# A change to a kernel

A Trainium2 kernel in Tile for eight cores. Each change is traced through the code before it is run; then its result is given, and at the end why.

## The inputs

From the reference program:

~~~python
kernel_name = 'mk_early_fusion_d1_tok_img1024_r4_722d51'
~~~

The reference program's inputs, by name, type and shape, before any split over the cores:

~~~text
x: bfloat16 [8, 256, 64, 2]
txt: bfloat16 [8, 128, 256]
L0_tok_log_dt: bfloat16 [256]
L0_tok_inv_A_real: bfloat16 [256, 64]
L0_tok_A_imag: bfloat16 [256, 64]
L0_tok_B_ri: bfloat16 [256, 64, 2]
L0_attn_W_ret: bfloat16 [256, 256]
L0_attn_b_ret: bfloat16 [256]
L0_attn_ln1_scale: bfloat16 [256]
L0_attn_ln1_bias: bfloat16 [256]
L0_attn_W1: bfloat16 [256, 1024]
L0_attn_b1: bfloat16 [1024]
L0_attn_W2: bfloat16 [1024, 256]
L0_attn_b2: bfloat16 [256]
L0_attn_ln2_scale: bfloat16 [256]
L0_attn_ln2_bias: bfloat16 [256]
L0_ffn_gate_w: bfloat16 [8, 256]
L0_ffn_we_gate: bfloat16 [8, 256, 256]
L0_ffn_we_up: bfloat16 [8, 256, 256]
L0_ffn_we_down: bfloat16 [8, 256, 256]
L0_ffn_ws_gate: bfloat16 [512, 256]
L0_ffn_ws_up: bfloat16 [512, 256]
L0_ffn_ws_down: bfloat16 [256, 512]
~~~

## The kernel

This version passes the check below.

~~~python
import math
import ml_dtypes
import numpy as np
import concourse.bass as bass
from concourse import mybir
from concourse.replica_groups import get_dma_mask_from_physical, logical_to_physical_core_id
from concourse.libnrt import CoreAddress
BF = mybir.dt.bfloat16
F32 = mybir.dt.float32
U32 = mybir.dt.uint32
ALU = mybir.AluOpType
ACT = mybir.ActivationFunctionType
EPS = 1e-5
CAP = 960
def input_shard_spec():
    ax = ("core_a", "core_b", "hbm")
    return {
        "x": (None, ax, None, None),
        "txt": (ax, None, None),
        "L0_tok_log_dt": (ax,),
        "L0_tok_inv_A_real": (ax, None),
        "L0_tok_A_imag": (ax, None),
        "L0_tok_B_ri": (ax, None, None),
    }
def _consts():
    s = np.arange(128)
    td = np.where(s[:, None] <= s[None, :], 2.0 ** -(s[None, :] - s[:, None] + 2.0), 0.0)
    to = 2.0 ** -(128.0 + s[None, :] - s[:, None] + 2.0)
    tri = (s[:, None] < s[None, :]).astype(np.float64)
    lt = np.zeros((8, 8, 128))
    for pid in range(8):
        lt[:pid, pid, :] = 1.0
    c = np.concatenate([td, to, tri], axis=1)
    return c.astype(ml_dtypes.bfloat16), lt.reshape(8, 1024).astype(ml_dtypes.bfloat16)
def _peer(arm, rank):
    node = arm.pa.node_id
    logical = arm.logical - arm.logical % 8 + rank
    phys = logical_to_physical_core_id(logical, node)
    to = CoreAddress.from_physical(phys)
    mask = get_dma_mask_from_physical(arm.pa.phys, phys)
    return to.rid, to.pnc, mask
def _split_masks(arm):
    peers = [_peer(arm, c) for c in range(8)]
    far = [c for c in range(8) if peers[c][2] != 0xFFFF]
    near = [c for c in range(8) if peers[c][2] == 0xFFFF]
    out = {}
    used = 0
    if far:
        bits = [b for b in range(16) if peers[far[0]][2] >> b & 1]
        n = len(bits) // len(far)
        for k, c in enumerate(far):
            m = sum(1 << b for b in bits[k * n : (k + 1) * n])
            out[c] = m
            used |= m
    bits = [b for b in range(16) if not used >> b & 1]
    n = len(bits) // len(near)
    for k, c in enumerate(near):
        out[c] = sum(1 << b for b in bits[k * n : (k + 1) * n])
    return peers, out
def kernel(tc, ins, outs):
    nc = tc.nc
    out = outs[0]
    V, S, P, T, SY = nc.vector, nc.scalar, nc.gpsimd, nc.tensor, nc.sync
    pid = nc.vector.partition_id()
    import contextlib
    ET = mybir.EngineType
    st = contextlib.ExitStack()
    with st:
        cp = st.enter_context(tc.sbuf_pool(name="cp", bufs=1))
        wk = st.enter_context(tc.sbuf_pool(name="wk", bufs=2))
        ps = st.enter_context(tc.psum_pool(name="ps", bufs=1))
        def trp():
            return ps.tile([128, 8, 128], BF, name="tr", tag="tr", bufs=2)
        def pb():
            return ps.tile([128, 512], F32, name="pb", tag="pb", bufs=5)
        wmt = ps.tile([128, 512], F32, name="wmt", tag="wm", bufs=1)
        Hd = cp.tile([128, 2, 256], BF, name="Hd")
        CN = cp.tile([8, 24], BF, name="CN")
        O0 = cp.tile([128, 3, 8, 256], BF, name="O0")
        cc = st.enter_context(
            tc.collective(replica_groups=[list(range(8))], shared_outs=[Hd[:], CN[:], O0[:]], sems=6)
        )
        st.enter_context(tc.manual_schedule(engines={ET.PE, ET.Activation, ET.DVE, ET.Pool, ET.SP}))
        ident = cp.tile([128, 128], BF, name="ident")
        P.memset(ident[:], 0.0)
        P.affine_select(
            out=ident[:], in_=ident[:], pattern=[[-1, 128]], compare_op=ALU.not_equal,
            fill=1.0, base=0, channel_multiplier=1,
        )
        P0 = cp.tile([32, 256], BF, name="P0")
        ld = cp.tile([32, 1], BF, name="ld")
        xt = cp.tile([128, 2, 128], BF, name="xt")
        scr = cp.tile([128, 4], F32, name="scr")
        V.memset(scr[:], 0.0)
        SY.dma_start(out=ld[:], in_=ins["L0_tok_log_dt"][:].unsqueeze(1))
        S.dma_start(out=P0[:, 0:64], in_=ins["L0_tok_inv_A_real"][:, :])
        S.activation(scr[:, 0:1], scr[:, 1:2], ACT.Exp)
        SY.dma_start(out=P0[:, 64:128], in_=ins["L0_tok_A_imag"][:, :])
        SY.dma_start(
            out=xt[:],
            in_=ins["x"][:, :, :, :].flatten().rearrange("(k p f) -> p k f", k=2, p=128),
        )
        SY.dma_start(out=P0[:, 128:256], in_=ins["L0_tok_B_ri"][:, :, :].rearrange("h n r -> h (n r)"))
        wgn = cp.tile([128, 20, 256], BF, name="wgn")
        wun = cp.tile([128, 20, 256], BF, name="wun")
        wdn = cp.tile([128, 2, 8, 256], BF, name="wdn")
        wsdn = cp.tile([128, 2, 512], BF, name="wsdn")
        txt = cp.tile([128, 256], BF, name="txt")
        wret = cp.tile([128, 2, 256], BF, name="wret")
        c1, c2 = _consts()
        cdram = nc.inline_tensor(c1, name="ktab")
        cdram2 = nc.inline_tensor(c2, name="kltt")
        tab = cp.tile([128, 384], BF, name="tab")
        ltt = cp.tile([8, 1024], BF, name="ltt")
        td, to, tri = tab[:, 0:128], tab[:, 128:256], tab[:, 256:384]
        rowz = cp.tile([128, 512], BF, name="rowz")
        T12 = cp.tile([12, 128], BF, name="T12")
        gb2 = cp.tile([128, 2, 256], BF, name="gb2")
        w1 = cp.tile([128, 2, 1024], BF, name="w1")
        w2 = cp.tile([128, 8, 256], BF, name="w2")
        gwn = cp.tile([8, 256], BF, name="gwn")
        P.memset(rowz[:], 0.0)
        ones = cp.tile([128, 128], BF, name="ones")
        P.memset(ones[:], 1.0)
        mhalf = cp.tile([128, 2], F32, name="mhalf")
        P.memset(mhalf[:], -0.5)
        iota8 = cp.tile([128, 8], F32, name="iota8")
        P.iota(iota8[:], [[1, 8]], base=0, channel_multiplier=0, allow_small_or_imprecise_dtypes=True)
        Z = cp.tile([128, 2, 41, 16], F32, name="Z")
        P.memset(Z[:, 0, 8, :], 1.0)
        P.memset(Z[:, 1, 8, :], 0.0)
        P.memset(O0[:].rearrange("p t r f -> p (t r f)").bitcast(F32), 0.0)
        def load_gu(nm, t, half):
            SY.dma_start(
                out=t[:, 4 + 8 * half : 12 + 8 * half, :],
                in_=ins["L0_ffn_we_" + nm][4 * half : 4 * half + 4, :, :]
                .rearrange("e i h -> (e i) h").rearrange("(b p) h -> p b h", p=128),
            )
        for sh, t in (("ws_gate", wgn), ("ws_up", wun)):
            SY.dma_start(out=t[:, 0:4, :], in_=ins["L0_ffn_" + sh][:, :].rearrange("(b p) h -> p b h", p=128))
        SY.dma_start(out=txt[:], in_=ins["txt"][0, :, :])
        load_gu("gate", wgn, 0)
        load_gu("up", wun, 0)
        SY.dma_start(out=T12[0:8, :], in_=ins["L0_attn_b1"][:].rearrange("(k p) -> k p", p=128))
        SY.dma_start(out=T12[8:10, :], in_=ins["L0_attn_ln1_scale"][:].rearrange("(k p) -> k p", p=128))
        SY.dma_start(out=T12[10:12, :], in_=ins["L0_attn_ln1_bias"][:].rearrange("(k p) -> k p", p=128))
        SY.dma_start(out=rowz[0:1, 0:256], in_=ins["L0_attn_b_ret"][:].unsqueeze(0))
        SY.dma_start(out=rowz[0:1, 256:512], in_=ins["L0_attn_b2"][:].unsqueeze(0))
        SY.dma_start(out=wret[:], in_=ins["L0_attn_W_ret"][:, :].rearrange("(k p) f -> p k f", p=128))
        SY.dma_start(out=tab[:], in_=cdram[:, :])
        load_gu("gate", wgn, 1)
        load_gu("up", wun, 1)
        SY.dma_start(out=w1[:], in_=ins["L0_attn_W1"][:, :].rearrange("(k p) f -> p k f", p=128))
        SY.dma_start(out=gb2[:, 0, :], in_=ins["L0_attn_ln2_scale"][:].partition_broadcast(128))
        SY.dma_start(out=gb2[:, 1, :], in_=ins["L0_attn_ln2_bias"][:].partition_broadcast(128))
        SY.dma_start(out=gwn[:], in_=ins["L0_ffn_gate_w"][:, :])
        SY.dma_start(out=ltt[:], in_=cdram2[:, :])
        SY.dma_start(out=wsdn[:], in_=ins["L0_ffn_ws_down"][:, :].rearrange("(k p) i -> p k i", p=128))
        SY.dma_start(out=w2[:], in_=ins["L0_attn_W2"][:, :].rearrange("(k p) f -> p k f", p=128))
        wgT = cp.tile([128, 20, 2, 128], BF, name="wgT")
        wuT = cp.tile([128, 20, 2, 128], BF, name="wuT")
        wdT = cp.tile([128, 20, 2, 128], BF, name="wdT")
        def down_src(b, hc):
            if b < 4:
                return wsdn[:, hc, b * 128 : b * 128 + 128]
            e, ic = (b - 4) // 2, (b - 4) % 2
            return wdn[:, hc, e, ic * 128 : ic * 128 + 128]
        def wtrans(dst, b0, src_of):
            tp = trp()
            for j in range(8):
                b, hc = b0 + j // 2, j % 2
                T.transpose(tp[:, j, :], src_of(b, hc), ident[:])
            for q in range(2):
                S.copy(
                    dst[:, b0 + 2 * q : b0 + 2 * q + 2].rearrange("p b k i -> p (b k i)"),
                    tp[:, 4 * q : 4 * q + 4, :].rearrange("p j i -> p (j i)"),
                )
        work = []
        for b0 in range(0, 20, 4):
            work.append((wgT, b0, lambda b, hc: wgn[:, b, hc * 128 : hc * 128 + 128]))
            work.append((wuT, b0, lambda b, hc: wun[:, b, hc * 128 : hc * 128 + 128]))
        for b0 in range(0, 20, 4):
            work.append((wdT, b0, down_src))
        def warm(n):
            for _ in range(n):
                T.matmul(wmt[:, 256:384], lhsT=ident[:], rhs=ident[:], start=True, stop=True)
        def fill(n=1):
            for _ in range(n):
                if work:
                    wtrans(*work.pop(0))
        Pps, Pp2 = pb(), pb()
        Pe = Pps[:, 0:32].rearrange("p (q h) -> p q h", q=2)
        Pb = Pp2[:, 0:48].rearrange("p (q h) -> p q h", q=3)
        ldb = ld[:, 0:1].to_broadcast([32, 64])
        def move(dst, l, hb, start=True, stop=True):
            T.matmul(
                dst[hb * 64 : hb * 64 + 64], lhsT=l, rhs=ident[0:32, hb * 16 : hb * 16 + 16], start=start, stop=stop
            )
        for hb in range(2):
            move(Pe[:, 0, :], ldb, hb, stop=False)
            move(Pe[:, 0, :], P0[:, 0:64], hb, start=False)
            move(Pe[:, 1, :], ldb, hb)
        for hb in range(2):
            move(Pb[:, 0, :], P0[:, 64:128], hb)
        for hb in range(2):
            move(Pb[:, 1, :], P0[:, 128::2], hb)
            move(Pb[:, 2, :], P0[:, 129::2], hb)
        Cps = pb()
        Cq = Cps[:, 0:256].rearrange("p (r c h) -> p r c h", r=2, c=8)
        idv = ident[:].rearrange("p (c h) -> p c h", c=4)
        for k in range(2):
            for hb in range(2):
                for r in range(2):
                    T.matmul(
                        Cq[hb * 64 : hb * 64 + 64, r, 4 * k : 4 * k + 4, :],
                        lhsT=xt[:, k, r::2], rhs=idv[:, :, hb * 16 : hb * 16 + 16],
                        start=True, stop=True,
                    )
        Ex = cp.tile([128, 2, 16], F32, name="Ex")
        S.activation(Ex[:], Pe, ACT.Exp)
        S.activation(scr[:, 0:1], scr[:, 1:2], ACT.Gelu_apprx_tanh)
        sm = cp.tile([128, 8, 16], F32, name="sm")
        wi, s1, e4, den, nr, rd = (sm[:, i, :] for i in range(6))
        q_ = Ex[:, 0, :]
        V.tensor_tensor(wi, Ex[:, 1, :], Pb[:, 0, :], ALU.mult)
        V.scalar_tensor_tensor(s1, q_, 0.25, q_, ALU.mult, ALU.mult)
        V.scalar_tensor_tensor(e4, wi, 0.25, wi, ALU.mult, ALU.mult)
        V.tensor_tensor(e4, e4, s1, ALU.add)
        V.scalar_tensor_tensor(den, q_, 1.0, e4, ALU.add, ALU.add)
        V.tensor_scalar(nr, e4, -1.0, 1.0, ALU.mult, ALU.add)
        V.reciprocal(rd, den)
        V.tensor_tensor(Z[:, 0, 9, :], nr, rd, ALU.mult)
        V.tensor_tensor(Z[:, 1, 9, :], wi, rd, ALU.mult)
        V.tensor_scalar(Z[:, :, 0, :], Pb[:, 1:3, :], 2.0, 0.0, ALU.mult, ALU.add)
        Crep = cp.tile([128, 2, 16, 8, 8], BF, name="Crep")
        for r in range(2):
            S.copy(
                Crep[:, r], Cq[:, r].rearrange("p c h -> p h c").unsqueeze(3).to_broadcast([128, 16, 8, 8])
            )
        H1 = 12
        def cmul(dst, src, pw, m, tag, to=None):
            for eng, h0, h1, nm in ((V, 0, H1, "v"), (P, H1, 16, "p")):
                n = h1 - h0
                t = wk.tile([128, 2, 2, m, n], F32, name="cm" + nm + tag, tag="cm" + nm + tag, bufs=1)
                eng.tensor_tensor(
                    t[:],
                    Z[:, :, src, h0:h1].unsqueeze(1).to_broadcast([128, 2, 2, m, n]),
                    Z[:, :, pw, h0:h1].unsqueeze(2).unsqueeze(3).to_broadcast([128, 2, 2, m, n]),
                    ALU.mult,
                )
                o = [
                    Z[:, r, dst, h0:h1] if to is None else to[:, r, h0:h1, dst].rearrange("p h m -> p m h")
                    for r in range(2)
                ]
                eng.tensor_tensor(o[0], t[:, 0, 0], t[:, 1, 1], ALU.subtract)
                eng.tensor_tensor(o[1], t[:, 0, 1], t[:, 1, 0], ALU.add)
        Ub = cp.tile([128, 3, 16, 32], BF, name="Ub")
        def ubcopy(k):
            for j, (ri, sg) in enumerate(((0, 1.0), (0, -1.0), (1, -1.0))):
                S.activation(
                    Ub[:, j, :, 16 * k : 16 * k + 16],
                    Z[:, ri, 8 + 16 * k : 24 + 16 * k, :].rearrange("p b h -> p h b"),
                    ACT.Copy, scale=sg,
                )
        for m in (1, 2, 4, 8):
            cmul(slice(9 + m, 9 + 2 * m), slice(9, 9 + m), 8 + m, m, "u%d" % m)
        fill(2)
        ubcopy(0)
        cmul(slice(25, 41), slice(9, 25), 24, 16, "u16")
        fill(1)
        ubcopy(1)
        cmul(slice(1, 3), slice(0, 41, 40), 40, 2, "w1")
        cmul(slice(2, 5), slice(0, 3), 2, 3, "w2")
        BWb = cp.tile([128, 2, 16, 8], BF, name="BWb")
        S.copy(BWb[:, :, :, 0:4], Z[:, :, 0:4, :].rearrange("p r a h -> p r h a"))
        cmul(slice(4, 8), slice(0, 4), 4, 4, "w3", to=BWb)
        Sb = cp.tile([64, 32, 32], BF, name="Sb")
        Gp = cp.tile([128, 2, 2, 16, 8, 8], BF, name="Gp")
        fill(1)
        Kps = [[pb(), pb()] for _ in range(2)]
        for hq in range(4):
            hs = slice(hq * 4, hq * 4 + 4)
            for cr in range(2):
                V.tensor_tensor(
                    Gp[:, cr, :, hs],
                    Crep[:, cr, hs].unsqueeze(1).to_broadcast([128, 2, 4, 8, 8]),
                    BWb[:, :, hs, :].unsqueeze(3).to_broadcast([128, 2, 4, 8, 8]),
                    ALU.mult,
                )
            for h0 in range(hq * 4, hq * 4 + 4, 2):
                for k, (cr, br, u) in enumerate(((0, 0, 0), (0, 1, 2), (1, 0, 2), (1, 1, 1))):
                    for h in (h0, h0 + 1):
                        for hb in range(2):
                            pr = slice(hb * 64, hb * 64 + 64)
                            T.matmul(
                                Kps[hq // 2][hb][h % 2 * 64 : h % 2 * 64 + 64, (h % 8) // 2 * 32 : (h % 8) // 2 * 32 + 32],
                                lhsT=Gp[pr, cr, br, h].rearrange("p c a -> p (c a)"),
                                rhs=Ub[pr, u, h, :],
                                start=(k == 0), stop=(k == 3),
                            )
        for hh in range(2):
            for par in range(2):
                for hb, eng in ((0, S.copy), (1, V.tensor_copy)):
                    eng(
                        Sb[:, :, hb * 16 + hh * 8 + par : hb * 16 + hh * 8 + 8 : 2],
                        Kps[hh][hb][par * 64 : par * 64 + 64, 0:128].rearrange("p (h b) -> p b h", b=32),
                    )
        Hs = cp.tile([64, 4, 256], BF, name="Hs")
        V.transpose(Hs[:].rearrange("p c (a b) -> p b (c a)", b=32), Sb[:])
        V.memset(wdn[:, :, 0, 0:1], 0.0)
        for hc in range(2):
            SY.dma_start(
                out=wdn[:, hc, :, :],
                in_=ins["L0_ffn_we_down"][:, hc * 128 : hc * 128 + 128, :].rearrange("e p i -> p e i"),
            )
        mv = {k: cp.tile([128, 3, 2], F32, name="mv" + k) for k in "abcd"}
        rs = {k: cp.tile([128, 3], F32, name="rs" + k) for k in "abcd"}
        def stats(src, k, t):
            bs = wk.tile([128, 6], F32, name="bs", tag="bs", bufs=3)
            V.bn_stats(bs[:], src)
            V.bn_aggr(mv[k][:, t, :], bs[:])
            V.tensor_scalar(rs[k][:, t : t + 1], mv[k][:, t, 1:2], EPS, 0.0, ALU.add, ALU.add)
            P.tensor_tensor(rs[k][:, t : t + 1], rs[k][:, t : t + 1], mhalf[:, 0:1], ALU.pow)
        def norm(dst, s, k, t):
            V.tensor_scalar(dst, s, mv[k][:, t, 0:1], rs[k][:, t : t + 1], ALU.subtract, ALU.mult)
        xn = [cp.tile([128, 256], BF, name="xn%d" % t) for t in range(3)]
        fill(3)
        for arm in tc.SwitchCoreId([ET.Pool], n=128):
            peers, masks = _split_masks(arm)
            r = arm.logical % 8
            tr = []
            for c in range(8):
                rid, pnc, _ = peers[c]
                tr.append(
                    bass.RemoteDMATransfer(
                        dma_engine_mask=masks[c],
                        srcs=[Hs[(c // 4) * 32 : (c // 4) * 32 + 32, c % 4, :]],
                        dsts=[
                            bass.Dst(
                                Hd[(r % 4) * 32 : (r % 4) * 32 + 32, r // 4, :],
                                rid=rid, pnc=pnc, write_sem=cc.sems[0].sem,
                            )
                        ],
                    )
                )
            cc.remote_dma_fused(tr)
        th = [cp.tile([128, 256], BF, name="th%d" % t) for t in range(3)]
        hp = [cp.tile([128, 256], F32, name="hp%d" % t) for t in range(3)]
        src = [Hd[:, 0, :], Hd[:, 1, :], txt[:]]
        def transp2(s):
            tp = trp()
            for k in range(2):
                T.transpose(tp[:, k, :], s[:, k * 128 : k * 128 + 128], ident[:])
            return tp
        def ret_gate(t, tp):
            xT = wk.tile([128, 2, 128], BF, name="xT", tag="xT")
            S.copy(xT[:], tp[:, 0:2, :])
            sp = pb()
            T.matmul(sp[:, 0:256], lhsT=ones[:], rhs=rowz[:, 0:256], start=True, stop=False)
            for k in range(2):
                T.matmul(sp[:, 0:256], lhsT=xT[:, k, :], rhs=wret[:, k, :], start=False, stop=(k == 1))
            S.activation(th[t][:], sp[:, 0:256], ACT.Tanh, scale=0.5)
        stats(txt[:], "a", 2)
        norm(xn[2][:], txt[:], "a", 2)
        pt = pb()
        T.matmul(pt[:, 0:12], lhsT=T12[:], rhs=ident[0:12, 0:12], start=True, stop=True)
        fb = cp.tile([128, 12], F32, name="fb")
        S.copy(fb[:], pt[:, 0:12])
        ret_gate(2, transp2(xn[2][:]))
        gwT = cp.tile([128, 2, 8], BF, name="gwT")
        tpg = trp()
        for hc in range(2):
            T.transpose(tpg[:, hc, 0:8], gwn[:, hc * 128 : hc * 128 + 128], ident[0:8, 0:8])
        S.copy(gwT[:], tpg[:, 0:2, 0:8])
        P.tensor_tensor(hp[2][:], src[2], gb2[:, 1, :], ALU.add)
        rp = [pb() for _ in range(3)]
        T.matmul(rp[2][:, 0:256], lhsT=ident[:], rhs=xn[2][:], start=True, stop=False)
        T.matmul(rp[2][:, 0:256], lhsT=td, rhs=th[2][:], start=False, stop=False)
        warm(6)
        cc.wait_inc(cc.sems[0], 16, acquire=[Hd[:]])
        stats(src[0], "a", 0)
        stats(src[1], "a", 1)
        norm(xn[0][:], src[0], "a", 0)
        norm(xn[1][:], src[1], "a", 1)
        tp = [transp2(xn[0][:])]
        tp.append(transp2(xn[1][:]))
        xT = [wk.tile([128, 2, 128], BF, name="xT", tag="xT") for _ in range(2)]
        sp = [pb() for _ in range(2)]
        for t in range(2):
            S.copy(xT[t][:], tp[t][:, 0:2, :])
        for t in range(2):
            T.matmul(sp[t][:, 0:256], lhsT=ones[:], rhs=rowz[:, 0:256], start=True, stop=False)
            for k in range(2):
                T.matmul(sp[t][:, 0:256], lhsT=xT[t][:, k, :], rhs=wret[:, k, :], start=False, stop=(k == 1))
            S.activation(th[t][:], sp[t][:, 0:256], ACT.Tanh, scale=0.5)
            T.matmul(rp[t][:, 0:256], lhsT=ident[:], rhs=xn[t][:], start=True, stop=False)
        T.matmul(rp[0][:, 0:256], lhsT=td, rhs=th[0][:], start=False, stop=True)
        T.matmul(rp[1][:, 0:256], lhsT=to, rhs=th[0][:], start=False, stop=False)
        warm(2)
        T.matmul(rp[1][:, 0:256], lhsT=td, rhs=th[1][:], start=False, stop=True)
        T.matmul(rp[2][:, 0:256], lhsT=to, rhs=th[1][:], start=False, stop=True)
        fill(1)
        warm(6)
        z = [wk.tile([128, 256], BF, name="z%d" % t, tag="z%d" % t) for t in range(3)]
        hT = cp.tile([128, 2, 384], BF, name="hT")
        def to_hT(t):
            tp = transp2(z[t][:])
            for k in range(2):
                o = hT[:, k, t * 128 : t * 128 + 128]
                if t == 0:
                    S.activation(
                        o, tp[:, k, :], ACT.Identity, scale=fb[:, 8 + k : 9 + k], bias=fb[:, 10 + k : 11 + k]
                    )
                else:
                    V.tensor_scalar(
                        o, tp[:, k, :], fb[:, 8 + k : 9 + k], fb[:, 10 + k : 11 + k], ALU.mult, ALU.add
                    )
        stats(rp[0][:, 0:256], "b", 0)
        stats(rp[1][:, 0:256], "b", 1)
        norm(z[0][:], rp[0][:, 0:256], "b", 0)
        to_hT(0)
        norm(z[1][:], rp[1][:, 0:256], "b", 1)
        warm(8)
        stats(rp[2][:, 0:256], "b", 2)
        to_hT(1)
        norm(z[2][:], rp[2][:, 0:256], "b", 2)
        fill(2)
        for t in range(2):
            P.tensor_tensor(hp[t][:], src[t], gb2[:, 1, :], ALU.add)
        ge = cp.tile([128, 8, 384], BF, name="ge")
        def ffn1(c0, n):
            for f2 in range(4):
                fp = pb()
                for j in range(2):
                    f = f2 * 2 + j
                    for k in range(2):
                        T.matmul(
                            fp[:, j * 256 : j * 256 + n], lhsT=w1[:, k, f * 128 : f * 128 + 128],
                            rhs=hT[:, k, c0 : c0 + n], start=(k == 0), stop=(k == 1),
                        )
                for j in range(2):
                    f = f2 * 2 + j
                    S.activation(
                        ge[:, f, c0 : c0 + n], fp[:, j * 256 : j * 256 + n], ACT.Gelu_apprx_tanh,
                        bias=fb[:, f : f + 1],
                    )
        to_hT(2)
        ffn1(0, 256)
        ffn1(256, 128)
        op = [None] * 3
        def ffn2(t):
            op[t] = pb()
            o = op[t]
            T.matmul(o[:, 0:256], lhsT=ones[:], rhs=rowz[:, 256:512], start=True, stop=False)
            for k in range(2):
                T.matmul(
                    o[:, k * 128 : k * 128 + 128], lhsT=hT[:, k, t * 128 : t * 128 + 128], rhs=ident[:],
                    start=False, stop=False,
                )
            for f in range(8):
                T.matmul(
                    o[:, 0:256], lhsT=ge[:, f, t * 128 : t * 128 + 128], rhs=w2[:, f, :], start=False, stop=(f == 7)
                )
        ffn2(0)
        S.activation(scr[:, 2:3], scr[:, 1:2], ACT.Silu)
        ffn2(1)
        ffn2(2)
        fill(2)
        x3T = cp.tile([128, 2, 384], BF, name="x3T")
        h2 = cp.tile([128, 3, 256], F32, name="h2")
        x3 = [cp.tile([128, 256], BF, name="x3%d" % t) for t in range(3)]
        lgp = [None] * 3
        lgs = cp.tile([128, 3, 8], F32, name="lgs")
        mx = cp.tile([128, 3, 8], F32, name="mx")
        ix = cp.tile([128, 3, 8], U32, name="ix")
        u1 = [wk.tile([128, 256], F32, name="u1", tag="u1") for _ in range(3)]
        def ln2_u(t):
            V.scalar_tensor_tensor(
                u1[t][:], op[t][:, 0:256], mv["c"][:, t, 0:1], gb2[:, 0, :], ALU.subtract, ALU.mult
            )
        def ln2_h(t):
            V.scalar_tensor_tensor(h2[:, t, :], u1[t][:], rs["c"][:, t : t + 1], hp[t][:], ALU.mult, ALU.add)
            stats(h2[:, t, :], "d", t)
        def ln3(t):
            norm(x3[t][:], h2[:, t, :], "d", t)
            tp = transp2(x3[t][:])
            S.copy(x3T[:, :, t * 128 : t * 128 + 128], tp[:, 0:2, :])
            lgp[t] = pb()
            for k in range(2):
                T.matmul(
                    lgp[t][:, 0:8], lhsT=x3T[:, k, t * 128 : t * 128 + 128], rhs=gwT[:, k, :],
                    start=(k == 0), stop=(k == 1),
                )
        def top2(t):
            V.tensor_copy(lgs[:, t, :], lgp[t][:, 0:8])
            V.max(mx[:, t, :], lgs[:, t, :])
            V.max_index(ix[:, t, :], mx[:, t, :], lgs[:, t, :])
        act = cp.tile([128, 20, 384], BF, name="act")
        raw = cp.tile([128, 16, 384], BF, name="raw")
        cB = cp.tile([128, 8, 384], BF, name="cB")
        pend = {}
        def gu_mm(b, c0=0, n=384):
            gp, up = pb(), pb()
            for w, o in ((wgT, gp), (wuT, up)):
                for k in range(2):
                    T.matmul(
                        o[:, 0:n], lhsT=w[:, b, k, :], rhs=x3T[:, k, c0 : c0 + n], start=(k == 0), stop=(k == 1)
                    )
            sg = wk.tile([128, 384], BF, name="sg", tag="sg", bufs=4)
            S.activation(sg[:, 0:n], gp[:, 0:n], ACT.Silu)
            pend[b] = (up, sg)
        def gu_dve(b, dst, n=384):
            up, sg = pend.pop(b)
            V.tensor_tensor(dst, up[:, 0:n], sg[:, 0:n], ALU.mult)
        def gu_block(b, dst, c0=0, n=384):
            gu_mm(b, c0, n)
            gu_dve(b, dst, n)
        def ln2_a(t):
            stats(op[t][:, 0:256], "c", t)
        NB = 8
        def gu_tile(b, t):
            o = pb()
            c = t * 128
            for q, w in enumerate((wgT, wuT)):
                for k in range(2):
                    T.matmul(
                        o[:, q * 128 : q * 128 + 128], lhsT=w[:, b, k, :], rhs=x3T[:, k, c : c + 128],
                        start=(k == 0), stop=(k == 1),
                    )
            sg = wk.tile([128, 128], BF, name="sgt", tag="sgt", bufs=6)
            S.activation(sg[:], o[:, 0:128], ACT.Silu)
            pend[b, t] = (o, sg)
        def gu_tile_dve(b, t):
            o, sg = pend.pop((b, t))
            dst = act[:, b, t * 128 : t * 128 + 128] if b < 4 else raw[:, b - 4, t * 128 : t * 128 + 128]
            V.tensor_tensor(dst, o[:, 128:256], sg[:], ALU.mult)
        ln2_a(0)
        ln2_u(0)
        ln2_h(0)
        ln2_a(1)
        ln2_u(1)
        warm(6)
        ln3(0)
        ln2_h(1)
        ln2_a(2)
        for b in range(0, 3):
            gu_tile(b, 0)
        ln2_u(2)
        fill(1)
        ln3(1)
        top2(0)
        ln2_h(2)
        for b in range(0, 3):
            gu_tile_dve(b, 0)
        for b in range(3, 6):
            gu_tile(b, 0)
        ln3(2)
        for b in range(3, 6):
            gu_tile_dve(b, 0)
        for b in range(6, NB):
            gu_tile(b, 0)
            gu_tile_dve(b, 0)
        top2(1)
        top2(2)
        ixf = cp.tile([128, 3, 2], F32, name="ixf")
        V.tensor_copy(ixf[:], ix[:, :, 0:2])
        m0 = cp.tile([128, 3, 8], F32, name="m0")
        m1 = cp.tile([128, 3, 8], F32, name="m1")
        mk = cp.tile([128, 3, 8], BF, name="mk")
        io = iota8[:].unsqueeze(1).to_broadcast([128, 3, 8])
        V.tensor_tensor(m0[:], io, ixf[:, :, 0:1].to_broadcast([128, 3, 8]), ALU.is_equal)
        V.tensor_tensor(m1[:], io, ixf[:, :, 1:2].to_broadcast([128, 3, 8]), ALU.is_equal)
        V.tensor_tensor(mk[:], m0[:], m1[:], ALU.add)
        dl = cp.tile([128, 3, 8], F32, name="dl")
        V.tensor_tensor(dl[:], lgs[:], mx[:, :, 0:1].to_broadcast([128, 3, 8]), ALU.subtract)
        tnh = cp.tile([128, 3, 8], F32, name="tnh")
        S.activation(tnh[:], dl[:], ACT.Tanh, scale=0.5)
        for b in range(NB):
            gu_tile(b, 1)
            gu_tile_dve(b, 1)
        cps = pb()
        T.matmul(cps[:, 0:24], lhsT=ones[:], rhs=mk[:].rearrange("p t e -> p (t e)"), start=True, stop=True)
        cnt = cp.tile([1, 24], BF, name="cnt")
        V.tensor_copy(cnt[:], cps[0:1, 0:24])
        inc = cc.remote_dma_broadcast_einops(CN[:], cnt[:], remote_sem=cc.sems[1], repeat="R p c -> S (R p) c")
        cc.wait_inc(cc.sems[1], inc, acquire=[CN[:]])
        fill(20)
        for b in range(NB):
            gu_tile(b, 2)
            gu_tile_dve(b, 2)
        ex = cp.tile([128, 3, 8], F32, name="ex")
        ed = cp.tile([128, 3, 8], F32, name="ed")
        V.tensor_scalar(ed[:], tnh[:], -1.0, 1.0, ALU.mult, ALU.add)
        V.reciprocal(ed[:], ed[:])
        V.scalar_tensor_tensor(
            ex[:].rearrange("p t e -> p (t e)"), tnh[:].rearrange("p t e -> p (t e)"), 1.0,
            ed[:].rearrange("p t e -> p (t e)"), ALU.add, ALU.mult,
        )
        sme = cp.tile([128, 3], F32, name="sme")
        V.tensor_reduce(sme[:], ex[:], mybir.AxisListType.X, ALU.add)
        wm = cp.tile([128, 3, 8], F32, name="wm")
        V.tensor_tensor(wm[:], ex[:], mk[:], ALU.mult)
        den2 = cp.tile([128, 3], F32, name="den2")
        V.tensor_reduce(den2[:], wm[:], mybir.AxisListType.X, ALU.add)
        V.scalar_tensor_tensor(den2[:], sme[:], 1e-20, den2[:], ALU.mult, ALU.add)
        rdn = cp.tile([128, 3], F32, name="rdn")
        V.reciprocal(rdn[:], den2[:])
        V.tensor_tensor(wm[:], wm[:], rdn[:].unsqueeze(2).to_broadcast([128, 3, 8]), ALU.mult)
        for b in range(NB, 11):
            gu_block(b, raw[:, b - 4, :])
        ltsel = cp.tile([8, 128], BF, name="ltsel")
        V.tensor_copy(ltsel[:], ltt[:, bass.ds(pid * 128, 128)])
        pp = pb()
        for t in range(3):
            o = pp[:, t * 8 : t * 8 + 8]
            T.matmul(o, lhsT=tri, rhs=mk[:, t, :], start=True, stop=False)
            for t2 in range(t):
                T.matmul(o, lhsT=ones[:], rhs=mk[:, t2, :], start=False, stop=False)
            for t2 in range(3):
                T.matmul(o, lhsT=ltsel[:], rhs=CN[:, t2 * 8 : t2 * 8 + 8], start=False, stop=(t2 == 2))
        comb = cp.tile([128, 3, 8], BF, name="comb")
        V.scalar_tensor_tensor(
            comb[:], pp[:, 0:24].rearrange("p (t e) -> p t e", t=3), float(CAP), wm[:], ALU.is_lt, ALU.mult
        )
        gu_block(11, raw[:, 7, :])
        def comb_bcast(e):
            cb = pb()
            for t in range(3):
                T.matmul(
                    cb[:, t * 128 : t * 128 + 128], lhsT=comb[:, t, e : e + 1].to_broadcast([128, 128]),
                    rhs=ident[:], start=True, stop=True,
                )
            S.copy(cB[:, e, :], cb[:, 0:384])
        PW = (4, 6, 8, 10, 12, 14)
        def weigh(e):
            for b in (4 + 2 * e, 5 + 2 * e):
                eng = P if b in PW else V
                eng.tensor_tensor(act[:, b, :], raw[:, b - 4, :], cB[:, e, :], ALU.mult)
        for e in range(8):
            comb_bcast(e)
            gu_block(12 + e, raw[:, 8 + e, :])
            if e:
                weigh(e - 1)
        weigh(7)
        order = [b for b in range(20) if b not in PW] + list(PW)
        Y = cp.tile([128, 3, 256], BF, name="Y")
        pieces = ((0, 0, 256), (1, 0, 256), (2, 0, 256))
        for i, (t, f0, f1) in enumerate(pieces):
            yp = pb()
            n = f1 - f0
            for b in order:
                T.matmul(
                    yp[:, 0:n], lhsT=act[:, b, t * 128 : t * 128 + 128],
                    rhs=wdT[:, b].rearrange("p k i -> p (k i)")[:, f0:f1],
                    start=(b == order[0]), stop=(b == order[-1]),
                )
            V.tensor_tensor(Y[:, t, f0:f1], yp[:, 0:n], h2[:, t, f0:f1], ALU.add)
            for arm in tc.SwitchCoreId([ET.Pool], n=128):
                rid, pnc, mask = _peer(arm, 0)
                r = arm.logical % 8
                cc.remote_dma(
                    O0[:, t, r, f0:f1], Y[:, t, f0:f1], remote_sem=cc.sems[2 + i], pid=pnc, routing_id=rid,
                    dma_engine_mask=mask,
                )
                if r == 0:
                    tot = 0
                    for q in range(8):
                        tot += bin(get_dma_mask_from_physical(
                            logical_to_physical_core_id(arm.logical + q, arm.pa.node_id), arm.pa.phys)).count("1")
                    cc.wait_inc(cc.sems[2 + i], tot, acquire=[O0[:, t, :, f0:f1]])
            SY.dma_start(
                out=out[:, t * 128 : t * 128 + 128, f0:f1].rearrange("r p f -> p r f"),
                in_=O0[:, t, :, f0:f1],
            )
~~~

## The check

Each version is built for the chip and then run in the instruction-level simulator with its race detector on. The run must end, and the outputs must be finite and agree with the reference within bounds. A version can fail by a data race, a semaphore race, a deadlock, NaN or inf, wrong values, a read of memory that it has not written, or a refusal by the build. The simulator fills memory that was never written with NaN and refuses most reads of bytes that still belong to an earlier tile. Tile gives a tile its slot at its first write; tiles of one tag take their slots in the order in which the code first writes them, while other ready work may be reordered; a deadlock over slots is found when the kernel is built.

## Change 1, to the kernel above

~~~diff
--- before.py
+++ after.py
@@ -72,8 +72,7 @@
         def trp():
             return ps.tile([128, 8, 128], BF, name="tr", tag="tr", bufs=2)
         def pb():
-            return ps.tile([128, 512], F32, name="pb", tag="pb", bufs=5)
-        wmt = ps.tile([128, 512], F32, name="wmt", tag="wm", bufs=1)
+            return ps.tile([128, 512], F32, name="pb", tag="pb", bufs=6)
         Hd = cp.tile([128, 2, 256], BF, name="Hd")
         CN = cp.tile([8, 24], BF, name="CN")
         O0 = cp.tile([128, 3, 8, 256], BF, name="O0")
@@ -156,7 +155,6 @@
         SY.dma_start(out=gwn[:], in_=ins["L0_ffn_gate_w"][:, :])
         SY.dma_start(out=ltt[:], in_=cdram2[:, :])
         SY.dma_start(out=wsdn[:], in_=ins["L0_ffn_ws_down"][:, :].rearrange("(k p) i -> p k i", p=128))
-        SY.dma_start(out=w2[:], in_=ins["L0_attn_W2"][:, :].rearrange("(k p) f -> p k f", p=128))
         wgT = cp.tile([128, 20, 2, 128], BF, name="wgT")
         wuT = cp.tile([128, 20, 2, 128], BF, name="wuT")
         wdT = cp.tile([128, 20, 2, 128], BF, name="wdT")
@@ -165,13 +163,13 @@
                 return wsdn[:, hc, b * 128 : b * 128 + 128]
             e, ic = (b - 4) // 2, (b - 4) % 2
             return wdn[:, hc, e, ic * 128 : ic * 128 + 128]
-        def wtrans(dst, b0, src_of):
+        def wtrans(dst, b0, src_of, ev):
             tp = trp()
             for j in range(8):
                 b, hc = b0 + j // 2, j % 2
                 T.transpose(tp[:, j, :], src_of(b, hc), ident[:])
             for q in range(2):
-                S.copy(
+                ev(
                     dst[:, b0 + 2 * q : b0 + 2 * q + 2].rearrange("p b k i -> p (b k i)"),
                     tp[:, 4 * q : 4 * q + 4, :].rearrange("p j i -> p (j i)"),
                 )
@@ -182,12 +180,13 @@
         for b0 in range(0, 20, 4):
             work.append((wdT, b0, down_src))
         def warm(n):
+            w = pb()
             for _ in range(n):
-                T.matmul(wmt[:, 256:384], lhsT=ident[:], rhs=ident[:], start=True, stop=True)
-        def fill(n=1):
+                T.matmul(w[:, 0:128], lhsT=ident[:], rhs=ident[:], start=True, stop=True)
+        def fill(n=1, ev=None):
             for _ in range(n):
                 if work:
-                    wtrans(*work.pop(0))
+                    wtrans(*work.pop(0), ev or S.copy)
         Pps, Pp2 = pb(), pb()
         Pe = Pps[:, 0:32].rearrange("p (q h) -> p q h", q=2)
         Pb = Pp2[:, 0:48].rearrange("p (q h) -> p q h", q=3)
@@ -307,7 +306,8 @@
                     )
         Hs = cp.tile([64, 4, 256], BF, name="Hs")
         V.transpose(Hs[:].rearrange("p c (a b) -> p b (c a)", b=32), Sb[:])
-        V.memset(wdn[:, :, 0, 0:1], 0.0)
+        V.memset(w2[:, 0, 0:1], 0.0)
+        SY.dma_start(out=w2[:], in_=ins["L0_attn_W2"][:, :].rearrange("(k p) f -> p k f", p=128))
         for hc in range(2):
             SY.dma_start(
                 out=wdn[:, hc, :, :],
@@ -355,6 +355,7 @@
         def ret_gate(t, tp):
             xT = wk.tile([128, 2, 128], BF, name="xT", tag="xT")
             S.copy(xT[:], tp[:, 0:2, :])
+            warm(5)
             sp = pb()
             T.matmul(sp[:, 0:256], lhsT=ones[:], rhs=rowz[:, 0:256], start=True, stop=False)
             for k in range(2):
@@ -383,6 +384,7 @@
         norm(xn[0][:], src[0], "a", 0)
         norm(xn[1][:], src[1], "a", 1)
         tp = [transp2(xn[0][:])]
+        warm(5)
         tp.append(transp2(xn[1][:]))
         xT = [wk.tile([128, 2, 128], BF, name="xT", tag="xT") for _ in range(2)]
         sp = [pb() for _ in range(2)]
@@ -424,12 +426,15 @@
         stats(rp[2][:, 0:256], "b", 2)
         to_hT(1)
         norm(z[2][:], rp[2][:, 0:256], "b", 2)
-        fill(2)
+        fill(1)
         for t in range(2):
             P.tensor_tensor(hp[t][:], src[t], gb2[:, 1, :], ALU.add)
         ge = cp.tile([128, 8, 384], BF, name="ge")
-        def ffn1(c0, n):
+        def ffn1(c0, n, fills={}, third=None):
             for f2 in range(4):
+                fill(fills.get(f2, 0), V.tensor_copy)
+                if f2 == third:
+                    to_hT(2)
                 fp = pb()
                 for j in range(2):
                     f = f2 * 2 + j
@@ -444,9 +449,10 @@
                         ge[:, f, c0 : c0 + n], fp[:, j * 256 : j * 256 + n], ACT.Gelu_apprx_tanh,
                         bias=fb[:, f : f + 1],
                     )
-        to_hT(2)
-        ffn1(0, 256)
+        ffn1(0, 256, {1: 1, 2: 1, 3: 1}, 2)
         ffn1(256, 128)
+        ltsel = cp.tile([8, 128], BF, name="ltsel")
+        V.tensor_copy(ltsel[:], ltt[:, bass.ds(pid * 128, 128)])
         op = [None] * 3
         def ffn2(t):
             op[t] = pb()
@@ -465,7 +471,7 @@
         S.activation(scr[:, 2:3], scr[:, 1:2], ACT.Silu)
         ffn2(1)
         ffn2(2)
-        fill(2)
+        fill(20)
         x3T = cp.tile([128, 2, 384], BF, name="x3T")
         h2 = cp.tile([128, 3, 256], F32, name="h2")
         x3 = [cp.tile([128, 256], BF, name="x3%d" % t) for t in range(3)]
@@ -481,10 +487,12 @@
         def ln2_h(t):
             V.scalar_tensor_tensor(h2[:, t, :], u1[t][:], rs["c"][:, t : t + 1], hp[t][:], ALU.mult, ALU.add)
             stats(h2[:, t, :], "d", t)
-        def ln3(t):
+        def ln3(t, between=None):
             norm(x3[t][:], h2[:, t, :], "d", t)
             tp = transp2(x3[t][:])
             S.copy(x3T[:, :, t * 128 : t * 128 + 128], tp[:, 0:2, :])
+            if between:
+                between()
             lgp[t] = pb()
             for k in range(2):
                 T.matmul(
@@ -499,41 +507,27 @@
         raw = cp.tile([128, 16, 384], BF, name="raw")
         cB = cp.tile([128, 8, 384], BF, name="cB")
         pend = {}
-        def gu_mm(b, c0=0, n=384):
-            gp, up = pb(), pb()
-            for w, o in ((wgT, gp), (wuT, up)):
-                for k in range(2):
-                    T.matmul(
-                        o[:, 0:n], lhsT=w[:, b, k, :], rhs=x3T[:, k, c0 : c0 + n], start=(k == 0), stop=(k == 1)
-                    )
-            sg = wk.tile([128, 384], BF, name="sg", tag="sg", bufs=4)
-            S.activation(sg[:, 0:n], gp[:, 0:n], ACT.Silu)
-            pend[b] = (up, sg)
-        def gu_dve(b, dst, n=384):
-            up, sg = pend.pop(b)
-            V.tensor_tensor(dst, up[:, 0:n], sg[:, 0:n], ALU.mult)
-        def gu_block(b, dst, c0=0, n=384):
-            gu_mm(b, c0, n)
-            gu_dve(b, dst, n)
+        def unit(u, t):
+            o = pb()
+            for q, w in enumerate((wgT, wuT)):
+                for j in range(2):
+                    for k in range(2):
+                        T.matmul(
+                            o[:, q * 256 + j * 128 : q * 256 + j * 128 + 128], lhsT=w[:, 2 * u + j, k, :],
+                            rhs=x3T[:, k, t * 128 : t * 128 + 128], start=(k == 0), stop=(k == 1),
+                        )
+            sg = wk.tile([128, 256], BF, name="sg", tag="sg", bufs=6)
+            S.activation(sg[:], o[:, 0:256], ACT.Silu)
+            pend[u, t] = (o, sg)
+        def gate(u, t):
+            o, sg = pend.pop((u, t))
+            dst = act[:, 2 * u : 2 * u + 2] if u < 2 else raw[:, 2 * u - 4 : 2 * u - 2]
+            V.tensor_tensor(
+                dst[:, :, t * 128 : t * 128 + 128], o[:, 256:512].rearrange("p (j n) -> p j n", j=2),
+                sg[:].rearrange("p (j n) -> p j n", j=2), ALU.mult,
+            )
         def ln2_a(t):
             stats(op[t][:, 0:256], "c", t)
-        NB = 8
-        def gu_tile(b, t):
-            o = pb()
-            c = t * 128
-            for q, w in enumerate((wgT, wuT)):
-                for k in range(2):
-                    T.matmul(
-                        o[:, q * 128 : q * 128 + 128], lhsT=w[:, b, k, :], rhs=x3T[:, k, c : c + 128],
-                        start=(k == 0), stop=(k == 1),
-                    )
-            sg = wk.tile([128, 128], BF, name="sgt", tag="sgt", bufs=6)
-            S.activation(sg[:], o[:, 0:128], ACT.Silu)
-            pend[b, t] = (o, sg)
-        def gu_tile_dve(b, t):
-            o, sg = pend.pop((b, t))
-            dst = act[:, b, t * 128 : t * 128 + 128] if b < 4 else raw[:, b - 4, t * 128 : t * 128 + 128]
-            V.tensor_tensor(dst, o[:, 128:256], sg[:], ALU.mult)
         ln2_a(0)
         ln2_u(0)
         ln2_h(0)
@@ -542,25 +536,26 @@
         warm(6)
         ln3(0)
         ln2_h(1)
+        for u in range(2):
+            unit(u, 0)
         ln2_a(2)
-        for b in range(0, 3):
-            gu_tile(b, 0)
+        ln3(1, lambda: unit(2, 0))
         ln2_u(2)
-        fill(1)
-        ln3(1)
+        gate(0, 0)
+        gate(1, 0)
         top2(0)
         ln2_h(2)
-        for b in range(0, 3):
-            gu_tile_dve(b, 0)
-        for b in range(3, 6):
-            gu_tile(b, 0)
-        ln3(2)
-        for b in range(3, 6):
-            gu_tile_dve(b, 0)
-        for b in range(6, NB):
-            gu_tile(b, 0)
-            gu_tile_dve(b, 0)
+        for u in range(3, 6):
+            unit(u, 0)
+        gate(2, 0)
+        gate(3, 0)
+        ln3(2, lambda: unit(6, 0))
+        gate(4, 0)
         top2(1)
+        gate(5, 0)
+        gate(6, 0)
+        unit(7, 0)
+        gate(7, 0)
         top2(2)
         ixf = cp.tile([128, 3, 2], F32, name="ixf")
         V.tensor_copy(ixf[:], ix[:, :, 0:2])
@@ -573,21 +568,20 @@
         V.tensor_tensor(mk[:], m0[:], m1[:], ALU.add)
         dl = cp.tile([128, 3, 8], F32, name="dl")
         V.tensor_tensor(dl[:], lgs[:], mx[:, :, 0:1].to_broadcast([128, 3, 8]), ALU.subtract)
+        for u in range(8, 10):
+            unit(u, 0)
+            gate(u, 0)
         tnh = cp.tile([128, 3, 8], F32, name="tnh")
         S.activation(tnh[:], dl[:], ACT.Tanh, scale=0.5)
-        for b in range(NB):
-            gu_tile(b, 1)
-            gu_tile_dve(b, 1)
+        for u in range(2):
+            unit(u, 1)
+            gate(u, 1)
         cps = pb()
         T.matmul(cps[:, 0:24], lhsT=ones[:], rhs=mk[:].rearrange("p t e -> p (t e)"), start=True, stop=True)
         cnt = cp.tile([1, 24], BF, name="cnt")
         V.tensor_copy(cnt[:], cps[0:1, 0:24])
         inc = cc.remote_dma_broadcast_einops(CN[:], cnt[:], remote_sem=cc.sems[1], repeat="R p c -> S (R p) c")
         cc.wait_inc(cc.sems[1], inc, acquire=[CN[:]])
-        fill(20)
-        for b in range(NB):
-            gu_tile(b, 2)
-            gu_tile_dve(b, 2)
         ex = cp.tile([128, 3, 8], F32, name="ex")
         ed = cp.tile([128, 3, 8], F32, name="ed")
         V.tensor_scalar(ed[:], tnh[:], -1.0, 1.0, ALU.mult, ALU.add)
@@ -600,16 +594,21 @@
         V.tensor_reduce(sme[:], ex[:], mybir.AxisListType.X, ALU.add)
         wm = cp.tile([128, 3, 8], F32, name="wm")
         V.tensor_tensor(wm[:], ex[:], mk[:], ALU.mult)
+        for u in range(2, 5):
+            unit(u, 1)
+            gate(u, 1)
         den2 = cp.tile([128, 3], F32, name="den2")
         V.tensor_reduce(den2[:], wm[:], mybir.AxisListType.X, ALU.add)
         V.scalar_tensor_tensor(den2[:], sme[:], 1e-20, den2[:], ALU.mult, ALU.add)
         rdn = cp.tile([128, 3], F32, name="rdn")
         V.reciprocal(rdn[:], den2[:])
         V.tensor_tensor(wm[:], wm[:], rdn[:].unsqueeze(2).to_broadcast([128, 3, 8]), ALU.mult)
-        for b in range(NB, 11):
-            gu_block(b, raw[:, b - 4, :])
-        ltsel = cp.tile([8, 128], BF, name="ltsel")
-        V.tensor_copy(ltsel[:], ltt[:, bass.ds(pid * 128, 128)])
+        for u in range(5, 10):
+            unit(u, 1)
+            gate(u, 1)
+        for u in range(2):
+            unit(u, 2)
+            gate(u, 2)
         pp = pb()
         for t in range(3):
             o = pp[:, t * 8 : t * 8 + 8]
@@ -622,7 +621,8 @@
         V.scalar_tensor_tensor(
             comb[:], pp[:, 0:24].rearrange("p (t e) -> p t e", t=3), float(CAP), wm[:], ALU.is_lt, ALU.mult
         )
-        gu_block(11, raw[:, 7, :])
+        unit(2, 2)
+        gate(2, 2)
         def comb_bcast(e):
             cb = pb()
             for t in range(3):
@@ -631,28 +631,35 @@
                     rhs=ident[:], start=True, stop=True,
                 )
             S.copy(cB[:, e, :], cb[:, 0:384])
-        PW = (4, 6, 8, 10, 12, 14)
-        def weigh(e):
-            for b in (4 + 2 * e, 5 + 2 * e):
-                eng = P if b in PW else V
-                eng.tensor_tensor(act[:, b, :], raw[:, b - 4, :], cB[:, e, :], ALU.mult)
+        def weigh(eng, e, c0, c1):
+            n = c1 - c0
+            eng.tensor_tensor(
+                act[:, 4 + 2 * e : 6 + 2 * e, c0:c1], raw[:, 2 * e : 2 * e + 2, c0:c1],
+                cB[:, e, c0:c1].unsqueeze(1).to_broadcast([128, 2, n]), ALU.mult,
+            )
+        PE2 = (0, 2, 4)
         for e in range(8):
             comb_bcast(e)
-            gu_block(12 + e, raw[:, 8 + e, :])
-            if e:
-                weigh(e - 1)
-        weigh(7)
-        order = [b for b in range(20) if b not in PW] + list(PW)
+            if e < 7:
+                unit(3 + e, 2)
+            weigh(P if e in PE2 else V, e, 0, 256)
+            if e < 7:
+                gate(3 + e, 2)
+        for e in range(8):
+            weigh(V, e, 256, 384)
+        order = list(range(20))
+        order0 = [b for b in order if b not in (8, 9, 12, 13)] + [8, 9, 12, 13]
         Y = cp.tile([128, 3, 256], BF, name="Y")
         pieces = ((0, 0, 256), (1, 0, 256), (2, 0, 256))
         for i, (t, f0, f1) in enumerate(pieces):
             yp = pb()
             n = f1 - f0
-            for b in order:
+            ob = order if t == 2 else order0
+            for b in ob:
                 T.matmul(
                     yp[:, 0:n], lhsT=act[:, b, t * 128 : t * 128 + 128],
                     rhs=wdT[:, b].rearrange("p k i -> p (k i)")[:, f0:f1],
-                    start=(b == order[0]), stop=(b == order[-1]),
+                    start=(b == ob[0]), stop=(b == ob[-1]),
                 )
             V.tensor_tensor(Y[:, t, f0:f1], yp[:, 0:n], h2[:, t, f0:f1], ALU.add)
             for arm in tc.SwitchCoreId([ET.Pool], n=128):
~~~

### Trace

1. Hunks in order.
- `pb` goes from `bufs=5` to 6; `wmt` (tag `wm`) goes.
- The `w2` load moves from the first SP run to after `V.transpose(Hs…)`, behind `V.memset(w2[:, 0, 0:1], 0.0)`; the memset on `wdn` goes.
- `wtrans`/`fill` take an evacuating engine; `warm` takes its own `pb` tile.
- `warm(5)` is added in `ret_gate` and between the two `transp2` calls.
- One `fill(2)` becomes `fill(1)`; `ffn1` takes fills and calls `to_hT(2)` at `f2 == 2`; `ltsel` moves up; `fill(2)` after `ffn2(2)` becomes `fill(20)`, and the old `fill(1)` and `fill(20)` go.
- `ln3` gets a `between`; `gu_*` are replaced by `unit`/`gate`; tag `sgt` goes, and `sg` is now [128,256] with 6 buffers.
- `weigh` handles two blocks and a column range; `PW` becomes `PE2`; the final accumulation uses `order0` or `order`.

2. PSUM space. `tr` is [128,8,128] bf16 = 2048 bytes, one bank, twice. `pb` is 512 fp32 = one bank, six times. 2 + 6 = 8 banks, which the Trainium skill's PSUM page gives as the whole. Before it was 2 + 5 + 1. SBUF: `sg` was 4·768 = 3072 bytes and `sgt` 6·256 = 1536; now `sg` is 6·512 = 3072. SBUF does not grow.

3. `w2` and `wdn`. Is any byte read before it is written? `w2` gets one element per partition from V, then the DMA overwrites all of [128,8,256]; the write-after-write is tracked, and SP waits for V. The first reader of `w2` is `ffn2(0)`, later in code. `wdn` loses its memset, but the two DMAs (hc = 0, 1) write [128,8,256] each, hence the whole tile. SP waits at `w2` for a V instruction that needs nothing later from SP: `ltt`, `wsdn`, `gwn` and the gate/up weights are queued earlier. No cycle forms.

4. Work list. 15 items: five gate/up pairs (10), then down groups d0, d4, d8, d12, d16. Pops: 2, 1, 1 give 4; `fill(3)` gives 7; `fill(1)` after the `rp` matmuls gives 8; `fill(1)` after z[2] gives 9. In `ffn1(0, 256, {1: 1, 2: 1, 3: 1}, 2)`, f2=0 pops none, f2=1 pops item 10 (the last `wuT`), f2=2 pops d0 and f2=3 pops d4. The second `ffn1` uses `{}`. `fill(20)` pops the last three. So all of `wgT`, `wuT` and `wdT` are written before the first `unit`. d4 reads `wdn` after its DMA in code.

5. `V.tensor_copy` as the evacuator: bf16 PSUM into bf16 SBUF, both halves on V. The PSUM page allows VectorE reads of any dtype at element alignment. Both copies sit on one engine, so they cannot collide in the bank with each other; PE's next use of the slot waits for the release.

6. `to_hT(2)` at f2 == 2. `z[2]` is normed before `ffn1`. It writes `hT` columns 256–383; `ffn1(0,256)` reads columns 0–255, and `ffn1(256,128)` comes afterwards. The `tr` slots: the fill's tile, then the transpose's tile; each is read before another two are opened. Closed.

7. `warm` on a `pb` tile. Tile `w` is written by PE at 0:128 and never read, so its release depends only on those matmuls. Every use opens and finishes in place. Does it hold a slot where few are left? In `ret_gate`, `pt` may also be live. At the added `warm(5)` after the wait, `rp[2]` is live: two tiles. Then sp0, rp0, sp1, rp1 join rp2: at most 5. `warm(2)` and `warm(6)` meet rp0, rp1, rp2: 4. At `warm(8)`, fewer. A `start=True` in `w` clears bits only in its own bank, so the open rp1 and rp2 groups in other banks keep theirs.

8. Slots in the router stretch, the tightest place. After `ffn2`, op0, op1 and op2 are live. `ln2_u(0)` and `ln2_u(1)` end op0 and op1. `warm(6)` opens and ends one. `ln3(0)` opens lgp0. `unit(0,0)`, `unit(1,0)`: op2, lgp0, u0, u1 = 4. `ln3(1, lambda: unit(2, 0))`: u2 makes 5, lgp1 makes 6. That is exactly six, and with five buffers lgp1 would wait for a later `ln2_u(2)` or gate. Nothing seventh is opened before `ln2_u(2)` (frees op2), `gate(0,0)`, `gate(1,0)` and `top2(0)` (frees lgp0). Then u2, lgp1 remain; `unit` 3, 4, 5 make 5. `gate(2,0)`, `gate(3,0)` leave lgp1, u4, u5; u6 and lgp2 make 5. `gate(4)`, `top2(1)`, `gate(5)`, `gate(6)` and then u7: lgp2 plus one. No deadlock. The `sg` live count peaks at 4 of 6.

9. Order on V and data in that stretch. `ln3(1)` norms `h2[:,1]` after `ln2_h(1)`; `ln3(2)` follows `ln2_h(2)`; `u1[2]` is written after `ln2_h(0)`, so two `u1` buffers suffice. `unit(2,0)` reads `x3T` columns 0–127, written by `ln3(0)`. `top2(t)` follows `ln3(t)` for each t. Consistent.

10. `unit`. Output offset q·256 + j·128 covers 0–511 in one bank. Each group does k=0 with start, k=1 with stop, before the next group starts. The later `start` clears the bits of the bank but not its data, as the PSUM page states, and finished groups are not added to again. Silu reads the gate half 0:256; `gate` multiplies the up half by `sg`, one PSUM input only. For u=0: act 0:2; u=2: raw 0:2; u=9: raw 14:16. The shapes are [128,2,128] on all three operands.

11. Coverage. t=0: 0–2, 3–5, 6, 7, 8–9. t=1: 0–1, 2–4, 5–9. t=2: 0–1, 2, then 3+e for e=0..6, i.e. 3–9. All 30 are emitted, each gated once, and no name of `gu_*` survives in the printed code.

12. `weigh`. For e, act 4+2e:6+2e takes raw 2e:2e+2, which is unit e+2, times `cB[:, e]`. Columns 0–255 need t=0, 1, gated before `pp`. Columns 256–383 run after the loop, when units 2–9 of t=2 are all gated. At e=7 no unit is opened, and raw 14:16 for t=2 came from `gate(9,2)` at e=6. P handles e = 0, 2, 4 with SBUF operands only, legal for GpSimd. A broadcast dimension of step 0 lies in the free dimensions. Act 4–19 is therefore fully written before the sums.

13. Final sums. `order0` holds 16 blocks plus 8, 9, 12, 13: 20 distinct. `start` and `stop` follow `ob[0]` = 0 and `ob[-1]` = 13 or 19. The sends and `cc.sems[2 + i]` are unchanged.

14. `ltsel`. `ltt` is loaded by SP near the start; the copy on V uses the same `pid` register as before, only earlier. `pp` reads it later. The `cps`, `cnt`, CN exchange keeps its semaphore and order; removing the fills after `cc.wait_inc` takes no wait with it, as all their transposes were already popped (step 4).

15. Weighing. The riskiest new access is the first write of lgp1, which needs the sixth `pb` slot. `bufs=6` provides it, and `ln2_u(2)` with the following gates frees slots before the next tile. The only residue is a write-only rotating tile in `warm`, whose release needs just its own PE writes. No fault was found, so the forecast is a pass.

Verdict before the run: it passes the check (chance of passing: 88 in 100).

### Result

The version passed the check.

## Why change 1 passed

A near version read memory that it had not written, or went out of bounds:

~~~text
concourse.bass_interp.WorkerFailure: Worker process crashed during simulation: 1 (exit code 1), 2 (exit code 1), 3 (exit code 1), 4 (exit code 1), 5 (exit code 1), 6 (exit code 1), 7 (exit code 1), 8 (exit code 1)
Worker 1 raised RuntimeError: Attempt to read data for sbuf tensor wdT_176 (id: 34) accessed memory that's uninitialized
(The other workers' errors are in this exception's `raised`, and on stderr.)
~~~

From that version to this one (the hunks that bear on the fault; 6 others are left out):

~~~diff
--- before.py
+++ after.py
@@ -425,12 +427,13 @@
         to_hT(1)
         norm(z[2][:], rp[2][:, 0:256], "b", 2)
-        fill(2)
+        fill(1)
         for t in range(2):
             P.tensor_tensor(hp[t][:], src[t], gb2[:, 1, :], ALU.add)
         ge = cp.tile([128, 8, 384], BF, name="ge")
-        def ffn1(c0, n, fills=()):
+        def ffn1(c0, n, fills={}, third=None):
             for f2 in range(4):
-                if f2 in fills:
-                    fill(1, V.tensor_copy)
+                fill(fills.get(f2, 0), V.tensor_copy)
+                if f2 == third:
+                    to_hT(2)
                 fp = pb()
                 for j in range(2):
@@ -447,7 +450,6 @@
                         bias=fb[:, f : f + 1],
                     )
-        to_hT(2)
-        ffn1(0, 256, (2,))
-        ffn1(256, 128, (0, 2))
+        ffn1(0, 256, {1: 1, 2: 1, 3: 1}, 2)
+        ffn1(256, 128)
         ltsel = cp.tile([8, 128], BF, name="ltsel")
         V.tensor_copy(ltsel[:], ltt[:, bass.ds(pid * 128, 128)])
@@ -470,5 +472,5 @@
         ffn2(1)
         ffn2(2)
-        fill(1)
+        fill(20)
         x3T = cp.tile([128, 2, 384], BF, name="x3T")
         h2 = cp.tile([128, 3, 256], F32, name="h2")
~~~

The place where it could most easily have broken is the queue `work`: 15 items of eight transposes each, emptied only by `fill`. The final sums read `wdT[:, b]` for all 20 blocks, and a block is written only when its item is popped. The deciding rule comes from the code: every item must be popped before its block is read.

This version pops 2 + 1 + 1, then `fill(3)`, then `fill(1)`: 8. `fill(1)` after `norm(z[2]...)` makes 9, `{1: 1, 2: 1, 3: 1}` makes 12, and `fill(20)` takes the remaining 3. `if work:` makes the surplus harmless.

The near version shares the first 8. Then `fill(2)` makes 10, `(2,)` makes 11, `(0, 2)` makes 13 and `fill(1)` makes 14. The printed diff shows no later `fill` in it, and this version has none after that place. The item left is the last one, `(wdT, 16, down_src)`, so `wdT` blocks 16 to 19 are never written. The message names `wdT_176` as uninitialized; it does not name the instruction, but the only reader of `wdT` in the printed code is the final matmul with `rhs=wdT[:, b]...`. Gate and up weights were complete there, since the first 10 items cover them. `fill(20)` is the line that prevents this, in the place of the `fill(1)` that left an item over.

On a chip. No chip run of this version is shown, and a pass in the simulator leaves that open.

The trace in hindsight. Step 4 decided it: its pops recount to 4, 7, 8, 9, 12 and 15, and "`fill(20)` pops the last three" is exactly what the near version lacks. Step 8's slots also recount: op2, lgp0, u0, u1, u2, lgp1 make six, and the `sg` peak is 4. Step 15 named the sixth `pb` slot as the riskiest access, while the near run failed on the transposes that step 4 had closed; what five buffers would do is not run. The pass settles the build's view of slots, and the simulator's view of the `ltsel` move and the `w2` load.

To carry over. When a change moves or re-spreads calls that drain a build-time work queue, add up the pops in emission order against the queue's length, and check that every item is popped before its block is read.
